# Limiting the Pool queue's outstanding indirect DMAs in the token scatter and the expert-output gather

A Trainium2 kernel in raw Bass, reviewed for correctness before it was run.

## The reference

~~~python
import numpy as np
import jax
import jax.numpy as jnp
def _softmax(x, axis=-1):
    return jax.nn.softmax(x, axis=axis)
def _gelu(x):
    return jax.nn.gelu(x, approximate=True)
def _silu(x):
    return jax.nn.silu(x)
def _sigmoid(x):
    return jax.nn.sigmoid(x)
def _layernorm(x, axis=-1, eps=1e-05):
    m = jnp.mean(x, axis=axis, keepdims=True)
    v = jnp.var(x, axis=axis, keepdims=True)
    return (x - m) / jnp.sqrt(v + eps)
def _scatter_add(tgt, idx, src, axis=0):
    return tgt.at[idx].add(src)
def _segment_sum(src, seg, n):
    return jax.ops.segment_sum(src, seg, n)
kernel_name = 'mk_seq_postln_d1_jaxref_r8_f89119'
def setup_inputs(seed: int=0):
    np.random.seed(seed)
    _w = jnp.asarray
    def _L0_attn_setup():
        import jax, jax.numpy as jnp
        import numpy as np
        from jax import lax
        B, T, D, H, K = (4, 256, 128, 512, 3)
        EPS = 1e-06
        def _rmsnorm(z, w):
            return z * lax.rsqrt(jnp.mean(z * z, axis=-1, keepdims=True) + EPS) * w
        key = jax.random.key(seed)
        ks = jax.random.split(key, 12)
        return {'x': jax.random.normal(ks[0], (B, T, D), jnp.float32), 'norm_w': jnp.ones((D,), jnp.float32), 'conv_w': jax.random.normal(ks[1], (D, 1, K), jnp.float32) * 0.1, 'conv_b': jax.random.normal(ks[2], (D,), jnp.float32) * 0.01, 'a': jnp.tanh(jax.random.normal(ks[3], (D,), jnp.float32)), 'b': jax.random.normal(ks[4], (D,), jnp.float32), 'mlp_norm_w': jnp.ones((D,), jnp.float32), 'w_gate': jax.random.normal(ks[5], (D, H), jnp.float32) * D ** (-0.5), 'b_gate': jnp.zeros((H,), jnp.float32), 'w_up': jax.random.normal(ks[6], (D, H), jnp.float32) * D ** (-0.5), 'b_up': jnp.zeros((H,), jnp.float32), 'w_down': jax.random.normal(ks[7], (H, D), jnp.float32) * H ** (-0.5), 'b_down': jnp.zeros((D,), jnp.float32)}
    _L0_attn_in = _L0_attn_setup()
    def _L0_ffn_setup():
        import jax, jax.numpy as jnp
        import numpy as np
        H = 128
        I = 88
        E = 64
        TOP_K = 8
        NG = 8
        TOPK_GROUP = 4
        N_SHARED = 2
        ROUTED_SCALE = 2.5
        S_I = I * N_SHARED
        def _route(x, gate_w, gate_bias):
            T = x.shape[0]
            logits = x @ gate_w.T
            scores = jax.nn.sigmoid(logits)
            scores_for_choice = scores + gate_bias[None, :]
            grp = scores_for_choice.reshape(T, NG, E // NG)
            group_scores = jnp.sum(jax.lax.top_k(grp, 2)[0], axis=-1)
            _, gidx = jax.lax.top_k(group_scores, TOPK_GROUP)
            gmask = jnp.zeros((T, NG), dtype=scores.dtype).at[jnp.arange(T)[:, None], gidx].set(1.0)
            emask = jnp.repeat(gmask, E // NG, axis=1)
            masked = jnp.where(emask > 0, scores_for_choice, 0.0)
            _, topk_idx = jax.lax.top_k(masked, TOP_K)
            topk_w = jnp.take_along_axis(scores, topk_idx, axis=1)
            topk_w = topk_w / (jnp.sum(topk_w, axis=-1, keepdims=True) + 1e-20)
            topk_w = topk_w * ROUTED_SCALE
            rw = jnp.zeros((T, E), dtype=scores.dtype).at[jnp.arange(T)[:, None], topk_idx].add(topk_w)
            return rw
        def _mlp(x, gw, uw, dw):
            return jax.nn.silu(x @ gw.T) * (x @ uw.T) @ dw.T
        key = jax.random.key(seed)
        ks = jax.random.split(key, 10)
        sc = 0.02
        return {'hidden_states': jax.random.normal(ks[0], (1, 128, H), dtype=jnp.float32), 'gate_w': sc * jax.random.normal(ks[1], (E, H), dtype=jnp.float32), 'gate_bias': sc * jax.random.normal(ks[2], (E,), dtype=jnp.float32), 'Wg': sc * jax.random.normal(ks[3], (E, I, H), dtype=jnp.float32), 'Wu': sc * jax.random.normal(ks[4], (E, I, H), dtype=jnp.float32), 'Wd': sc * jax.random.normal(ks[5], (E, H, I), dtype=jnp.float32), 'Sg': sc * jax.random.normal(ks[6], (S_I, H), dtype=jnp.float32), 'Su': sc * jax.random.normal(ks[7], (S_I, H), dtype=jnp.float32), 'Sd': sc * jax.random.normal(ks[8], (H, S_I), dtype=jnp.float32)}
    _L0_ffn_in = _L0_ffn_setup()
    _d = {'L0_attn_x': _L0_attn_in['x'], 'L0_attn_norm_w': _L0_attn_in['norm_w'], 'L0_attn_conv_w': _L0_attn_in['conv_w'], 'L0_attn_conv_b': _L0_attn_in['conv_b'], 'L0_attn_a': _L0_attn_in['a'], 'L0_attn_b': _L0_attn_in['b'], 'L0_attn_mlp_norm_w': _L0_attn_in['mlp_norm_w'], 'L0_attn_w_gate': _L0_attn_in['w_gate'], 'L0_attn_b_gate': _L0_attn_in['b_gate'], 'L0_attn_w_up': _L0_attn_in['w_up'], 'L0_attn_b_up': _L0_attn_in['b_up'], 'L0_attn_w_down': _L0_attn_in['w_down'], 'L0_attn_b_down': _L0_attn_in['b_down'], 'L0_ffn_gate_w': _L0_ffn_in['gate_w'], 'L0_ffn_gate_bias': _L0_ffn_in['gate_bias'], 'L0_ffn_Wg': _L0_ffn_in['Wg'], 'L0_ffn_Wu': _L0_ffn_in['Wu'], 'L0_ffn_Wd': _L0_ffn_in['Wd'], 'L0_ffn_Sg': _L0_ffn_in['Sg'], 'L0_ffn_Su': _L0_ffn_in['Su'], 'L0_ffn_Sd': _L0_ffn_in['Sd']}
    _x0 = _d['L0_attn_x']
    _d['L0_attn_x'] = jax.random.normal(jax.random.fold_in(jax.random.key(seed), 1), (4, 1024, 128), dtype=_x0.dtype)
    del _x0
    return _d
def reference(L0_attn_x, L0_attn_norm_w, L0_attn_conv_w, L0_attn_conv_b, L0_attn_a, L0_attn_b, L0_attn_mlp_norm_w, L0_attn_w_gate, L0_attn_b_gate, L0_attn_w_up, L0_attn_b_up, L0_attn_w_down, L0_attn_b_down, L0_ffn_gate_w, L0_ffn_gate_bias, L0_ffn_Wg, L0_ffn_Wu, L0_ffn_Wd, L0_ffn_Sg, L0_ffn_Su, L0_ffn_Sd):
    def _L0_attn_ref(x, norm_w, conv_w, conv_b, a, b, mlp_norm_w, w_gate, b_gate, w_up, b_up, w_down, b_down):
        import jax, jax.numpy as jnp
        import numpy as np
        from jax import lax
        B, T, D, H, K = (4, 256, 128, 512, 3)
        EPS = 1e-06
        def _rmsnorm(z, w):
            return z * lax.rsqrt(jnp.mean(z * z, axis=-1, keepdims=True) + EPS) * w
        y = _rmsnorm(x, norm_w)
        y_conv = lax.conv_general_dilated(y.transpose(0, 2, 1), conv_w, window_strides=(1,), padding=[(K // 2, K // 2)], dimension_numbers=('NCH', 'OIH', 'NCH'), feature_group_count=D) + conv_b[None, :, None]
        y_conv = y_conv.transpose(0, 2, 1)
        s = jnp.tanh(a)
        by = b * y
        def step(h, by_t):
            h = s * h + by_t
            return (h, h)
        _, y_ssm = lax.scan(step, jnp.zeros((x.shape[0], x.shape[2]), x.dtype), by.transpose(1, 0, 2))
        y_ssm = y_ssm.transpose(1, 0, 2)
        x = x + y_conv + y_ssm
        z = _rmsnorm(x, mlp_norm_w)
        h = jax.nn.silu(z @ w_gate + b_gate) * (z @ w_up + b_up)
        return x + h @ w_down + b_down
    def _L0_ffn_ref(hidden_states, gate_w, gate_bias, Wg, Wu, Wd, Sg, Su, Sd):
        import jax, jax.numpy as jnp
        import numpy as np
        H = 128
        I = 88
        E = 64
        TOP_K = 8
        NG = 8
        TOPK_GROUP = 4
        N_SHARED = 2
        ROUTED_SCALE = 2.5
        S_I = I * N_SHARED
        def _route(x, gate_w, gate_bias):
            T = x.shape[0]
            logits = x @ gate_w.T
            scores = jax.nn.sigmoid(logits)
            scores_for_choice = scores + gate_bias[None, :]
            grp = scores_for_choice.reshape(T, NG, E // NG)
            group_scores = jnp.sum(jax.lax.top_k(grp, 2)[0], axis=-1)
            _, gidx = jax.lax.top_k(group_scores, TOPK_GROUP)
            gmask = jnp.zeros((T, NG), dtype=scores.dtype).at[jnp.arange(T)[:, None], gidx].set(1.0)
            emask = jnp.repeat(gmask, E // NG, axis=1)
            masked = jnp.where(emask > 0, scores_for_choice, 0.0)
            _, topk_idx = jax.lax.top_k(masked, TOP_K)
            topk_w = jnp.take_along_axis(scores, topk_idx, axis=1)
            topk_w = topk_w / (jnp.sum(topk_w, axis=-1, keepdims=True) + 1e-20)
            topk_w = topk_w * ROUTED_SCALE
            rw = jnp.zeros((T, E), dtype=scores.dtype).at[jnp.arange(T)[:, None], topk_idx].add(topk_w)
            return rw
        def _mlp(x, gw, uw, dw):
            return jax.nn.silu(x @ gw.T) * (x @ uw.T) @ dw.T
        B, S, _ = hidden_states.shape
        x = hidden_states.reshape(B * S, H)
        rw = _route(x, gate_w, gate_bias)
        expert_out = jax.vmap(lambda gw_, uw_, dw_: _mlp(x, gw_, uw_, dw_))(Wg, Wu, Wd)
        routed = jnp.einsum('eth,te->th', expert_out, rw)
        shared = _mlp(x, Sg, Su, Sd)
        out = (routed + shared).reshape(B, S, H)
        return out
    x = L0_attn_x
    x = _layernorm(x + _L0_attn_ref(x, L0_attn_norm_w, L0_attn_conv_w, L0_attn_conv_b, L0_attn_a, L0_attn_b, L0_attn_mlp_norm_w, L0_attn_w_gate, L0_attn_b_gate, L0_attn_w_up, L0_attn_b_up, L0_attn_w_down, L0_attn_b_down), axis=-1)
    x = _layernorm(x + _L0_ffn_ref(x, L0_ffn_gate_w, L0_ffn_gate_bias, L0_ffn_Wg, L0_ffn_Wu, L0_ffn_Wd, L0_ffn_Sg, L0_ffn_Su, L0_ffn_Sd), axis=-1)
    return x
_drawn_inputs = setup_inputs
def setup_inputs(seed=0):
    import zlib
    import numpy as np
    out = dict(_drawn_inputs(seed))
    spreads = {'L0_attn_norm_w': (1.0, 0.2),
     'L0_attn_mlp_norm_w': (1.0, 0.2),
     'L0_attn_b_gate': (0.0, 0.302),
     'L0_attn_b_up': (0.0, 0.294),
     'L0_attn_b_down': (0.0, 0.1)}
    factors = {'L0_attn_conv_b': 8.0,
     'L0_ffn_gate_w': 8.0,
     'L0_ffn_gate_bias': 8.0,
     'L0_ffn_Wg': 8.0,
     'L0_ffn_Wu': 8.0,
     'L0_ffn_Wd': 8.0,
     'L0_ffn_Sg': 8.0,
     'L0_ffn_Su': 8.0,
     'L0_ffn_Sd': 8.0}
    for name, (base, spread) in spreads.items():
        noise = np.random.default_rng([zlib.crc32(name.encode()), seed]).standard_normal(out[name].shape)
        drawn = base * np.exp(spread * noise) if base else spread * noise
        out[name] = jnp.asarray(drawn.astype(out[name].dtype))
    for name, factor in factors.items():
        out[name] = (out[name] * factor).astype(out[name].dtype)
    return out
~~~

## The kernel before

This version passed the check below.

Parts that the change does not touch are left out, as marked.

~~~python
from contextlib import ExitStack
import concourse.bass as bass
from concourse import mybir
F32 = mybir.dt.float32
BF16 = mybir.dt.bfloat16
I32 = mybir.dt.int32
U32 = mybir.dt.uint32
ALU = mybir.AluOpType
ACT = mybir.ActivationFunctionType
AX_X = mybir.AxisListType.X
P = 128
NB = 4
T = 1024
NT = NB * T // P
C = 512
CT = C // P
NC = NB * T // C
SC = T // C
HID = 512
NM = HID // P
E = 64
I = 88
K = 8
NG = 8
EG = E // NG
TOPG = 4
SJ = 2
ROUTED_SCALE = 2.5
RMS_EPS = 1e-6
LN_EPS = 1e-5
BIG = 1e30
GONE = -3e38
FAR = float(1 << 20)
BATCHES = (3, 3, 2)
NBAT = len(BATCHES)
FIRST = [sum(BATCHES[:b]) for b in range(NBAT + 1)]
LAST = [f - 1 for f in FIRST[1:]]
EARLY = LAST[0]
ET = [n * CT * K + E for n in BATCHES]
ET0 = [sum(ET[:b]) for b in range(NBAT + 1)]
QUAD = 4
NQ = ET0[-1] // QUAD
Q0 = [e // QUAD for e in ET0]
UN = 4
SUM_AT = (17, 20, 23, 25)
SUMMED = len(SUM_AT) + 2
HALF = K // 2
ROUNDS = {0: (SUMMED - 2, 0), 1: (SUMMED - 2, HALF), 3: (SUMMED - 1, 0), 4: (SUMMED - 1, HALF)}
STATS = {2: (0, 1), 5: (2, 3), 6: (4, 5)}
WT = 2
assert SUMMED == NC - 2 and WT * UN // 2 == UN and SUM_AT[0] >= NT // WT
FILL_PARTS = 4
V_NORM, V_CW, V_CB, V_A, V_B, V_MN, V_BG, V_BU = 0, 1, 4, 5, 6, 7, 8, 8 + NM
NV = 8 + 2 * NM
M_LG, M_SS, M_YB = 0, 256, 264
H_RANK, H_CNT, H_END, H_START = 0, 256, 257, 320
OUT = [(c * CT, (c + 1) * CT) for c in range(NC - 1)] + [(t, t + 1) for t in range((NC - 1) * CT, NT)]
ROOTS = [(0, SUMMED * CT)] + OUT[SUMMED:]
GROUPS = ((0, 1), (1, 2), (2, 4), (4, NC))
def group_of(c):
    return max(g for g, (lo, hi) in enumerate(GROUPS) if lo <= c)
def batch_of(c):
    return max(b for b in range(NBAT) if FIRST[b] <= c)
def build(nc, x, vecs, w_gate, w_up, w_down, b_down, gate_wT, gate_bias, wgu, wd, sgu, sd, out, xs, os):
    with ExitStack() as ctx:
        def sb(name, shape, dt=F32):
            return ctx.enter_context(nc.sbuf_tensor(name, shape, dt))
        def psum(name, shape, dt=F32):
            return ctx.enter_context(nc.psum_tensor(name, shape, dt))
        def sem(name):
            return ctx.enter_context(nc.semaphore(name))
        wgu_sb = sb("wgu_sb", [P, E * 2 * I])
        wd_sb = sb("wd_sb", [I, E * P])
        mlpw_sb = sb("mlpw_sb", [P, 3 * HID])
        wgate_sb, wup_sb = mlpw_sb[:, 0:HID], mlpw_sb[:, HID:2 * HID]
        wdown_sb = mlpw_sb[:, 2 * HID:].rearrange("p (m d) -> p m d", d=P)
        bdown_sb = sb("bdown_sb", [P, P])
        gatew_sb = sb("gatew_sb", [P, E])
        gbias_sb = sb("gbias_sb", [P, E])
        sgu_sb = sb("sgu_sb", [P, 2, SJ, I])
        sd_sb = sb("sd_sb", [I, SJ, P])
        vec = sb("vec", [P, NV])
        tanh_a = sb("tanh_a", [P, 1])
        eps = sb("eps", [P, 2])
        ident = sb("ident", [P, P])
        ones = sb("ones", [P, P])
        ident_bf = sb("ident_bf", [E, E], BF16)
        ones_bf = sb("ones_bf", [P, P], BF16)
        before_bf = sb("before_bf", [P, P], BF16)
        lower_g = sb("lower_g", [P, NG, NG])
        iota_i = sb("iota_i", [E, max(ET)], I32)
        iota_f = sb("iota_f", [E, max(ET)])
        x_all = sb("x_all", [P, NT, P])
        x1r = sb("x1r", [P, NT, P])
        slots = sb("slots", [P, NT * K], U32)
        keys = sb("keys", [P, NT, K])
        wk = sb("wk", [P, NT * K])
        rw = sb("rw", [P, NT, E])
        key = sb("key", [P, NT, E])
        woff = sb("woff", [1, 2, ET0[-1]], I32)
        sel = sb("sel", [P, 4 * CT, E], BF16)
        ss1 = sb("ss1", [P, NT])
        root = sb("root", [P, 3, NT])
        inv = sb("inv", [P, 3, NT])
        nmean = sb("nmean", [P, NT])
        ycol = sb("ycol", [P, 1])
        stats = sb("stats", [P, CT, 6])
        mv = sb("mv", [P, NT, 2])
        group = sb("group", [P, 4, CT * NG])
        top = sb("top", [P, CT, K])
        wsum = sb("wsum", [P, 2, NT])
        ntile_i = sb("ntile_i", [E, 2], I32)
        ntile_bf = sb("ntile_bf", [E, 1], BF16)
        tile_end = sb("tile_end", [E, 1])
        start = sb("start", [P, E])
        ended = sb("ended", [E, max(ET)], BF16)
        arena = sb("arena", [P, 12288])
        used = [0]
        def cut(*shape):
            size = 1
            for s in shape:
                size *= s
            lo = used[0]
            used[0] += size
            assert used[0] <= 12288
            ap = arena[:, lo:lo + size]
            if len(shape) == 2:
                return ap.rearrange("p (a b) -> p a b", b=shape[1])
            if len(shape) == 4:
                return ap.rearrange("p (a b c d) -> p a b c d", b=shape[1], c=shape[2], d=shape[3])
            return ap
        score = cut(CT, E)
        choice = cut(CT, E)
        tab_a = cut(CT, E)
        tab_b = cut(CT, E)
        yr = cut(C)
        yT = cut(2, C + 2)
        scan = cut(2, C)
        x2T = cut(2, C)
        x2q = cut(C)
        diag = cut(C)
        zT = cut(C)
        sil = cut(2, C)
        h_sb = cut(NM, C)
        vr = cut(C)
        xq = cut(C)
        x1T = cut(C)
        used[0] = 0
        gbuf = cut(2, CT, K, P)
        xl = cut(4, QUAD * P)
        xg = cut(2, QUAD * P)
        hT = cut(2, QUAD * P)
        used[0] = 2 * CT * K * P
        x1Ts = cut(2, C)
        ssil = cut(SJ, C)
        hs = cut(SJ, C)
        egh = mlpw_sb[:, 0:4 * QUAD * I].rearrange("p (a b) -> p a b", b=QUAD * I)
        eg, eh = egh[:, 0:2, :], egh[:, 2:4, :]
        ol = sb("ol", [P, 4, QUAD * P])
        wtab = sb("wtab", [P, K * E])
        cst = sb("cst", [P, CT, 6])
        cmv = sb("cmv", [P, NT, 2])
        csd = sb("csd", [P, 3, NT])
        GU = psum("GU", [P, 4, 512])
        XT = psum("XT", [P, 512])
        HT = psum("HT", [P, 512])
        OT = psum("OT", [P, 512])
        MI = psum("MI", [P, 512])
        s_vec = sem("s_vec")
        s_bd = sem("s_bd")
        s_mlpw = sem("s_mlpw")
        s_shw = sem("s_shw")
        s_expw = sem("s_expw")
        d_x = [sem(f"d_x{c}") for c in range(NC)]
        s_zero = sem("s_zero")
        d_fill = [sem(f"d_fill{b}") for b in range(NBAT)]
        s_const = sem("s_const")
        s_cdve = sem("s_cdve")
        s_cact = sem("s_cact")
        dv = sem("dv")
        s_ss1 = sem("s_ss1")
        s_root1 = sem("s_root1")
        s_inv1 = sem("s_inv1")
        s_root2 = sem("s_root2")
        s_root3 = sem("s_root3")
        s_inv3 = sem("s_inv3")
        s_ycol = sem("s_ycol")
        s_yr = sem("s_yr")
        p_xT = sem("p_xT")
        p_yT = sem("p_yT")
        s_xb = sem("s_xb")
        s_xT = sem("s_xT")
        p_yb = sem("p_yb")
        s_yb = sem("s_yb")
        s_yT = sem("s_yT")
        s_x2 = sem("s_x2")
        s_sq2 = sem("s_sq2")
        p_ss2 = sem("p_ss2")
        s_diag = sem("s_diag")
        p_rs = sem("p_rs")
        s_z = sem("s_z")
        p_gu = sem("p_gu")
        s_sil = sem("s_sil")
        s_h = sem("s_h")
        p_dn = sem("p_dn")
        s_v = sem("s_v")
        s_mv = sem("s_mv")
        s_x1r = sem("s_x1r")
        p_x1 = sem("p_x1")
        s_x1T = sem("s_x1T")
        p_lg = sem("p_lg")
        s_sc = sem("s_sc")
        s_sel = sem("s_sel")
        p_rank = sem("p_rank")
        s_key = sem("s_key")
        s_nt = sem("s_nt")
        p_start = sem("p_start")
        s_slot = sem("s_slot")
        s_ended = sem("s_ended")
        p_erow = sem("p_erow")
        s_woff = sem("s_woff")
        p_x1s = sem("p_x1s")
        s_x1s = sem("s_x1s")
        p_sh = sem("p_sh")
        s_ssil = sem("s_ssil")
        s_sh = sem("s_sh")
        p_sd = sem("p_sd")
        s_res = sem("s_res")
        s_wk = sem("s_wk")
        d_scat = [sem(f"d_scat{b}") for b in range(NBAT)]
        d_ld = [sem(f"d_ld{r}") for r in range(4)]
        d_st = [sem(f"d_st{r}") for r in range(4)]
        d_gat = [sem(f"d_gat{c}") for c in range(NC - 1)]
        d_gat_half = [sem(f"d_gat_half{i}") for i in range(2 * CT)]
        p_tx = sem("p_tx")
        s_xg = sem("s_xg")
        p_eg = sem("p_eg")
        s_eg = sem("s_eg")
        s_eh = sem("s_eh")
        p_th = sem("p_th")
        s_ht = sem("s_ht")
        p_eo = sem("p_eo")
        s_eo = sem("s_eo")
        s_acc = sem("s_acc")
        s_cmv = sem("s_cmv")
        s_csd = sem("s_csd")
        s_ncmean = sem("s_ncmean")
        s_out_a = sem("s_out_a")
        s_out = sem("s_out")
        d_out = sem("d_out")
        xs_t = [a.rearrange("(n p) d -> p n d", p=P) for a in xs]
        os_t = [a.rearrange("(n p) d -> p n d", p=P) for a in os]
        x_t = x.rearrange("b (t p) d -> p (b t) d", p=P)
        out_t = out.rearrange("b (t p) d -> p (b t) d", p=P)
        def tiles(c):
            return range(c * CT, (c + 1) * CT)
        def span(c):
            return slice(c * CT, (c + 1) * CT)
        def ring(c):
            return slice(c % 4 * CT, (c % 4 + 1) * CT)
        def flat(ap):
            return ap.rearrange("p a b -> p (a b)")
        block = ctx.enter_context(nc.Block())
        @block.sync
        def _(sp):
            def load_x(c):
                sp.dma_start(x_all[:, span(c), :], x_t[:, span(c), :]).then_inc(d_x[c], 16)
            def fill(b, parts):
                n = ET[b] * P // parts
                for i in range(parts):
                    sp.dma_start(xs[b][i * n:(i + 1) * n, :].rearrange("(p n c) d -> p n (c d)", p=P, c=K),
                                 flat(ol[:, 0:2, :]).unsqueeze(1).to_broadcast([P, n // P // K, K * P])
                                 ).then_inc(d_fill[b], 16)
            sp.dma_start(vec[:, :], vecs).then_inc(s_vec, 16)
            load_x(0)
            load_x(1)
            sp.dma_start(bdown_sb[:, :], b_down.partition_broadcast(P)).then_inc(s_bd, 16)
            sp.dma_start(wgate_sb, w_gate).then_inc(s_mlpw, 16)
            sp.dma_start(wup_sb, w_up).then_inc(s_mlpw, 16)
            sp.dma_start(wdown_sb, w_down.rearrange("(m p) d -> p m d", p=P)).then_inc(s_mlpw, 16)
            for c in range(2, NC):
                load_x(c)
            sp.dma_start(gatew_sb[:, :], gate_wT).then_inc(s_shw, 16)
            sp.dma_start(gbias_sb[:, :], gate_bias.partition_broadcast(P)).then_inc(s_shw, 16)
            sp.dma_start(sgu_sb[:, :, :, :], sgu).then_inc(s_shw, 16)
            sp.dma_start(sd_sb[:, :, :], sd).then_inc(s_shw, 16)
            sp.wait_ge(s_zero, 1)
            fill(0, FILL_PARTS)
            sp.dma_start(wgu_sb[:, :], wgu).then_inc(s_expw, 16)
            sp.dma_start(wd_sb[:, :], wd).then_inc(s_expw, 16)
            for b in range(1, NBAT):
                fill(b, FILL_PARTS)
            def load(b, q, u):
                sp.dma_start(xl[:, u % 4, :].rearrange("p (t d) -> p t d", d=P),
                             xs_t[b][:, bass.ds(q * QUAD, QUAD), :]).then_inc(d_ld[u % 4], 16)
            def store(b, q, u):
                sp.wait_ge(s_eo, q + (Q0[b] + 1))
                sp.dma_start(os_t[b][:, bass.ds(q * QUAD, QUAD), :],
                             ol[:, u % 4, :].rearrange("p (t d) -> p t d", d=P)).then_inc(d_st[u % 4], 16)
            def load_next(q):
                if q + 4 < NQ:
                    b = max(i for i in range(NBAT) if Q0[i] <= q + 4)
                    if q + 4 == Q0[b]:
                        sp.wait_ge(d_scat[b], 16 * BATCHES[b] * CT * K)
                    sp.wait_ge(p_tx, q + 1)
                    load(b, q + 4 - Q0[b], q)
            def store_last(q):
                if q >= 3:
                    b = max(i for i in range(NBAT) if Q0[i] <= q - 3)
                    store(b, q - 3 - Q0[b], q + 1)
            sp.wait_ge(s_x1r, NC)
            sp.wait_ge(d_scat[0], 16 * BATCHES[0] * CT * K)
            for q in range(4):
                load(0, q, q)
            for b in range(NBAT):
                for q in range(Q0[b], Q0[b] + 4):
                    load_next(q)
                    store_last(q)
                with sp.Fori(1, (Q0[b + 1] - Q0[b]) // 4 - 1) as i:
                    for u in range(4):
                        sp.wait_ge(p_tx, i * 4 + (Q0[b] + u + 1))
                        load(b, i * 4 + (u + 4), u)
                        store(b, i * 4 + (u - 3), u + 1)
                for q in range(Q0[b + 1] - 4, Q0[b + 1]):
                    load_next(q)
                    store_last(q)
            for q in range(NQ, NQ + 3):
                store_last(q)
            for n, (lo, hi) in enumerate(OUT):
                if n < SUMMED:
                    sp.wait_ge(s_out_a, n + 1)
                else:
                    sp.wait_ge(s_out, n - SUMMED + 1)
                sp.dma_start(out_t[:, lo:hi, :], x_all[:, lo:hi, :]).then_inc(d_out, 16)
            sp.wait_ge(d_out, 16 * len(OUT))
        @block.gpsimd
        def _(pool):
            g = nc.gpsimd
            g.memset(ident[:, :], 0.0)
            g.memset(ones[:, :], 1.0)
            g.memset(ident_bf[:, :], 0.0)
            g.memset(ones_bf[:, :], 1.0)
            g.memset(before_bf[:, :], 1.0)
            g.memset(lower_g[:, :, :], 1.0).then_inc(s_const, 1)
            pool.wait_ge(s_const, 1)
            g.affine_select(out=ident[:, :], in_=ident[:, :], compare_op=ALU.not_equal, fill=1.0, base=0,
                            pattern=[[-1, P]], channel_multiplier=1)
            g.affine_select(out=ident_bf[:, :], in_=ident_bf[:, :], compare_op=ALU.not_equal, fill=1.0, base=0,
                            pattern=[[-1, E]], channel_multiplier=1)
            g.affine_select(out=before_bf[:, :], in_=before_bf[:, :], compare_op=ALU.is_gt, fill=0.0, base=0,
                            pattern=[[1, P]], channel_multiplier=-1)
            g.affine_select(out=lower_g[:, :, :], in_=lower_g[:, :, :], compare_op=ALU.is_gt, fill=0.0, base=0,
                            pattern=[[1, NG], [-1, NG]], channel_multiplier=0)
            g.iota(iota_i[:, :], pattern=[[1, max(ET)]], base=0, channel_multiplier=0).then_inc(s_const, 1)
            pool.wait_ge(s_bd, 16)
            for c in range(NC):
                pool.wait_ge(d_x[c], 16)
                g.tensor_tensor(x1r[:, span(c), :], x_all[:, span(c), :],
                                bdown_sb[:, :].unsqueeze(1).to_broadcast([P, CT, P]), ALU.add).then_inc(s_xb, 1)
            for b in range(NBAT):
                pool.wait_ge(s_x1r, FIRST[b + 1])
                pool.wait_ge(s_slot, b + 1)
                pool.wait_ge(d_fill[b], 16 * FILL_PARTS)
                for t in range(FIRST[b] * CT, FIRST[b + 1] * CT):
                    for k in range(K):
                        c = t * K + k
                        g.indirect_dma_start(
                            out=xs[b], out_offset=bass.IndirectOffsetOnAxis(ap=slots[:, c:c + 1], axis=0),
                            in_=x1r[:, t, :], in_offset=None).then_inc(d_scat[b], 16)
            def gather(c, i, k):
                col = (c * CT + i) * K + k
                return g.indirect_dma_start(
                    out=gbuf[:, c % 2, i, k, :], out_offset=None, in_=os[batch_of(c)],
                    in_offset=bass.IndirectOffsetOnAxis(ap=slots[:, col:col + 1], axis=0))
            for c in range(NC):
                b = batch_of(c)
                if c == FIRST[b]:
                    for r in range(4):
                        pool.wait_ge(d_st[r], 4 * Q0[b + 1])
                if c < NC - 1:
                    for k in range(K):
                        if c >= 2:
                            pool.wait_ge(s_acc, CT * K * (c - 2) + CT * (k + 1))
                        for i in range(CT):
                            gather(c, i, k).then_inc(d_gat[c], 16)
                else:
                    pool.wait_ge(s_acc, CT * K * (c - 1))
                    for i in range(CT):
                        for k in range(K):
                            gather(c, i, k).then_inc(d_gat_half[2 * i + k // HALF], 16)
        @block.tensor
        def _(pe):
            mm = nc.tensor.matmul
            tr = nc.tensor.transpose
            def transpose_x(k):
                pe.wait_ge(d_x[k], 16)
                if k >= 3:
                    pe.wait_ge(s_x1T, k - 2)
                elif k:
                    pe.wait_ge(s_xT, k)
                for i, t in enumerate(tiles(k)):
                    ins = tr(XT[:, i * P:(i + 1) * P], x_all[:, t, :], ident[:, :])
                ins.then_inc(p_xT, 1)
            def spread(c):
                pe.wait_ge(s_diag, c + 1)
                if c:
                    pe.wait_ge(s_h, NM * c - 1)
                mm(GU[:, 0, :], ones[:, :], diag, start=True, stop=True).then_inc(p_rs, 1)
            def transpose_y(k):
                pe.wait_ge(s_yr, k + 1)
                if k >= 2:
                    pe.wait_ge(s_v, k - 1)
                elif k:
                    pe.wait_ge(s_yT, k)
                for i in range(CT):
                    ins = tr(OT[:, i * P:(i + 1) * P], yr[:, i * P:(i + 1) * P], ident[:, :])
                ins.then_inc(p_yT, 1)
            def neighbour(k):
                if k < NC and k % SC < SC - 1:
                    pe.wait_ge(s_ycol, k // SC + 1)
                    if k >= 3:
                        pe.wait_ge(s_sc, k - 2)
                    mm(MI[:, M_YB:M_YB + 1], x_all[:, (k + 1) * CT, :], ycol[:, :], start=True,
                       stop=True).then_inc(p_yb, 1)
            def square_sums(k):
                pe.wait_ge(s_sq2, k + 1)
                if k >= 2:
                    pe.wait_ge(s_sc, k - 1)
                for i in range(CT):
                    ins = mm(MI[:, M_SS + i:M_SS + i + 1], x2q[:, i * P:(i + 1) * P], ones[:, 0:1], start=True,
                             stop=True)
                ins.then_inc(p_ss2, 1)
            def mlp_block(c, m):
                pe.wait_ge(s_z, c + 1)
                if m >= 2:
                    pe.wait_ge(s_h, NM * c + m - 1)
                mm(GU[:, 2 * (m % 2), :], wgate_sb[:, m * P:(m + 1) * P], zT, start=True, stop=True)
                mm(GU[:, 2 * (m % 2) + 1, :], wup_sb[:, m * P:(m + 1) * P], zT, start=True, stop=True).then_inc(p_gu, 1)
            def mlp_base(c):
                if c + 1 < NC:
                    pe.wait_ge(s_yT, c + 2)
                else:
                    pe.wait_ge(s_v, c)
                for i in range(CT):
                    tok = slice(i * P, (i + 1) * P)
                    mm(OT[:, tok], x2T[:, c % 2, tok], ident[:, :], start=(i == 0), stop=False, skip_group_check=True)
            def mlp_down(c, m):
                pe.wait_ge(s_h, NM * c + m + 1)
                for i in range(CT):
                    tok = slice(i * P, (i + 1) * P)
                    ins = mm(OT[:, tok], h_sb[:, m, tok], wdown_sb[:, m, :], start=False, stop=(m == NM - 1),
                             skip_group_check=True)
                if m == NM - 1:
                    ins.then_inc(p_dn, 1)
            def transpose_x1(c, k):
                pe.wait_ge(s_x1r, c + 1)
                if k < NC:
                    pe.wait_ge(s_xT, k + 1)
                else:
                    pe.wait_ge(s_x1T, c)
                for i, t in enumerate(tiles(c)):
                    ins = tr(XT[:, i * P:(i + 1) * P], x1r[:, t, :], ident[:, :])
                ins.then_inc(p_x1, 1)
            def logits(c):
                pe.wait_ge(s_x1T, c + 1)
                for i in range(CT):
                    ins = mm(MI[:, M_LG + i * E:M_LG + (i + 1) * E], x1T[:, i * P:(i + 1) * P], gatew_sb[:, :],
                             start=True, stop=True)
                ins.then_inc(p_lg, 1)
            def ranks(c):
                b = batch_of(c)
                pe.wait_ge(s_sel, c + 1)
                if c:
                    pe.wait_ge(s_key, c)
                if b and c == FIRST[b]:
                    pe.wait_ge(s_woff, b)
                for f in range(FIRST[b], c):
                    for t in range(f % 4 * CT, (f % 4 + 1) * CT):
                        mm(HT[:, 0:CT * E], ones_bf[:, :], sel[:, t, :].unsqueeze(1).to_broadcast([P, CT, E]),
                           start=(f == FIRST[b] and t % CT == 0), stop=False, skip_group_check=True)
                for i in range(CT - 1):
                    n = CT - 1 - i
                    mm(HT[:, (i + 1) * E:CT * E], ones_bf[:, :],
                       sel[:, c % 4 * CT + i, :].unsqueeze(1).to_broadcast([P, n, E]),
                       start=(c == FIRST[b] and i == 0), stop=False, skip_group_check=True)
                ins = mm(HT[:, 0:CT * E], before_bf[:, :], flat(sel[:, ring(c), :]), start=False, stop=True,
                         skip_group_check=True)
                if c in LAST:
                    n = BATCHES[b] * CT
                    for i in range(n):
                        t = (FIRST[b] * CT + i) % (4 * CT)
                        ins = mm(HT[0:E, H_CNT:H_CNT + 1], sel[:, t, :], ones_bf[:, 0:1], start=(i == 0),
                                 stop=(i == n - 1), skip_group_check=True)
                ins.then_inc(p_rank, 1)
            def starts(b):
                pe.wait_ge(s_nt, b + 1)
                mm(HT[:, H_START:H_START + E], ntile_bf[:, :].to_broadcast([E, P]), before_bf[0:E, 0:E], start=True,
                   stop=True)
                mm(HT[0:E, H_END:H_END + 1], before_bf[0:E, 0:E], ntile_bf[:, :], start=True, stop=False)
                mm(HT[0:E, H_END:H_END + 1], ident_bf[:, :], ntile_bf[:, :], start=False,
                   stop=True).then_inc(p_start, 1)
            def tile_experts(b):
                pe.wait_ge(s_ended, b + 1)
                mm(HT[0:1, 0:ET[b]], ones_bf[0:E, 0:1], ended[:, 0:ET[b]], start=True,
                   stop=True).then_inc(p_erow, 1)
            def step(k):
                front, mlp, route = k < NC, 1 <= k <= NC, 2 <= k < NC + 2
                c = k - 2
                if k == 0:
                    transpose_y(1)
                if k == 1:
                    pe.wait_ge(s_mlpw, 48)
                if k == 2:
                    pe.wait_ge(s_shw, 64)
                if mlp:
                    mlp_block(k - 1, 0)
                if route:
                    transpose_x1(c, k)
                if c == EARLY:
                    logits(c)
                if mlp:
                    mlp_block(k - 1, 1)
                if route and c != EARLY:
                    logits(c)
                if c >= 1 and c - 1 != EARLY:
                    ranks(c - 1)
                if mlp:
                    mlp_block(k - 1, 2)
                if c - 1 in LAST[1:]:
                    starts(batch_of(c - 1))
                if mlp:
                    mlp_block(k - 1, 3)
                    mlp_base(k - 1)
                neighbour(k + 1)
                if c == EARLY:
                    for m in range(NM // 2):
                        mlp_down(k - 1, m)
                    ranks(c)
                    starts(0)
                    for m in range(NM // 2, NM):
                        mlp_down(k - 1, m)
                if front:
                    square_sums(k)
                if mlp and c != EARLY:
                    for m in range(NM):
                        mlp_down(k - 1, m)
                if c - 1 in LAST:
                    tile_experts(batch_of(c - 1))
                if front:
                    spread(k)
                if k + 1 < NC:
                    transpose_x(k + 1)
                if k and k + 1 < NC:
                    transpose_y(k + 1)
            pe.wait_ge(s_const, 2)
            transpose_x(0)
            transpose_y(0)
            neighbour(0)
            for k in range(NC + 2):
                step(k)
            ranks(NC - 1)
            starts(NBAT - 1)
            def weight_starts(q, which, size):
                return nc.values_load_multi_w_load_instructions(
                    woff[0:1, which, bass.ds(q * QUAD, QUAD)], engines=[mybir.EngineType.PE],
                    min_val=0, max_val=(E - 1) * size,
                    skip_runtime_bounds_check_because="expert numbers are clamped to E - 1")[1]
            def is_at_least(q, n):
                return not isinstance(q, int) or q >= n
            def tr_x(q, u):
                pe.wait_ge(d_ld[u % 4], (q // 4 + 1) * 16 if isinstance(q, int) else (q - u) * 4 + 16 * (u // 4 + 1))
                if is_at_least(q, 1):
                    pe.wait_ge(s_xg, q)
                for i in range(QUAD):
                    ins = tr(XT[:, i * P:(i + 1) * P], xl[:, u % 4, i * P:(i + 1) * P], ident[:, :])
                ins.then_inc(p_tx, 1)
            def gate_up(q, u):
                at = weight_starts(q, 0, 2 * I)
                if isinstance(q, int) and q == NQ - 1:
                    pe.wait_ge(s_xg, NQ)
                for i in range(QUAD):
                    r = u % 2
                    ins = mm(GU[:, 2 * r + i // 2, (i % 2) * 2 * I:(i % 2 + 1) * 2 * I], xg[:, r, i * P:(i + 1) * P],
                             wgu_sb[:, bass.ds(at[i], 2 * I)], start=True, stop=True)
                ins.then_inc(p_eg, 1)
            def tr_h(q, u):
# ... lines 587 to 871 left out
        def _(dve):
# ... lines 873 to 996 left out
            def assign_slots(b):
                dve.wait_ge(p_start, b + 1)
                v.tensor_copy(tile_end[:, :], HT[0:E, H_END:H_END + 1])
                then(v.tensor_scalar(start[:, :], HT[:, H_START:H_START + E], float(P), -FAR, ALU.mult, ALU.add))
                lo, hi = FIRST[b] * CT, FIRST[b + 1] * CT
                then(v.tensor_tensor(key[:, lo:hi, :], key[:, lo:hi, :], bc(start[:, :].unsqueeze(1), P, hi - lo, E),
                                     ALU.add))
# ... lines 1004 to 1117 left out
            def add_round(c, k):
                if k == 0:
                    dve.wait_ge(d_gat[c], 16 * CT * K)
                else:
                    dve.wait_ge(s_acc, CT * K * c + CT * k)
# ... lines 1123 to 1215 left out
def kernel(**inputs):
# ... lines 1217 to 1240 left out
    aps = {n: nc.dram_tensor(n + "_dram", v.shape, mybir.dt.from_np(v.dtype), kind="ExternalInput").ap()
           for n, v in ins.items()}
    out = nc.dram_tensor("out_dram", (NB, T, P), F32, kind="ExternalOutput").ap()
    xs = [nc.dram_tensor(f"xs{b}_dram", (ET[b] * P, P), F32, kind="Internal").ap() for b in range(NBAT)]
    os = [nc.dram_tensor(f"os{b}_dram", (ET[b] * P, P), F32, kind="Internal").ap() for b in range(NBAT)]
# ... lines 1246 to 1249 left out
~~~

## The change

The change bounds how many indirect DMAs the Pool queue has outstanding at once. In the scatter of token rows into `xs`, after every `GROUP = 4` DMAs the Pool engine waits until the count on `d_scat[b]` corresponds to all but the newest four. In the gather from `os`, after each round of `CT` DMAs it waits until the count on `d_gat[c]` corresponds to the earlier rounds. Data flow, buffers and the final waits of the consumers stay as they were.

~~~diff
--- before.py
+++ after.py
@@ -49,8 +49,9 @@
 STATS = {2: (0, 1), 5: (2, 3), 6: (4, 5)}
 WT = 2
 assert SUMMED == NC - 2 and WT * UN // 2 == UN and SUM_AT[0] >= NT // WT
 FILL_PARTS = 4
+GROUP = 4
 V_NORM, V_CW, V_CB, V_A, V_B, V_MN, V_BG, V_BU = 0, 1, 4, 5, 6, 7, 8, 8 + NM
 NV = 8 + 2 * NM
 M_LG, M_SS, M_YB = 0, 256, 264
 H_RANK, H_CNT, H_END, H_START = 0, 256, 257, 320
@@ -366,8 +367,11 @@
                         c = t * K + k
                         g.indirect_dma_start(
                             out=xs[b], out_offset=bass.IndirectOffsetOnAxis(ap=slots[:, c:c + 1], axis=0),
                             in_=x1r[:, t, :], in_offset=None).then_inc(d_scat[b], 16)
+                        n = c + 1 - FIRST[b] * CT * K
+                        if n % GROUP == 0 and n > GROUP:
+                            pool.wait_ge(d_scat[b], 16 * (n - GROUP))
             def gather(c, i, k):
                 col = (c * CT + i) * K + k
                 return g.indirect_dma_start(
                     out=gbuf[:, c % 2, i, k, :], out_offset=None, in_=os[batch_of(c)],
@@ -382,8 +386,10 @@
                         if c >= 2:
                             pool.wait_ge(s_acc, CT * K * (c - 2) + CT * (k + 1))
                         for i in range(CT):
                             gather(c, i, k).then_inc(d_gat[c], 16)
+                        if k:
+                            pool.wait_ge(d_gat[c], 16 * CT * k)
                 else:
                     pool.wait_ge(s_acc, CT * K * (c - 1))
                     for i in range(CT):
                         for k in range(K):
~~~

## The check

The check is the build for the chip, then a run in the instruction-level simulator with its race detector on. The run must end, and the outputs must be finite and agree with the reference within bounds. The ways it can end:

A. it passes
B. a data race: two accesses to the same memory (SBUF, PSUM or DRAM) that nothing orders, a PSUM bank conflict among them
C. a semaphore race: a wait that different increments can meet, or an increment or clear that is not ordered with a wait and can change what the wait sees
D. deadlock or hang: instructions wait on each other for ever, whether the build finds the cycle, the simulator stops, or the run times out
E. NaN or inf turns up in an output or on the way
F. wrong values: finite, but they differ from the reference by more than the check allows
G. a read of memory that was never written or still holds another tile's data, or an access out of bounds
H. the build refuses the kernel: no space, an operand or instruction that the hardware rules do not allow, or a check of the builder such as low-precision accumulation
I. the chip stops the program with an error

## The review, before the run

The diff adds only Pool waits. No operand, shape, dtype or arithmetic changes, so the questions are progress, data ordering and what the semaphore counts mean.

**Progress.** In the scatter, `n` counts DMAs already issued in the batch. The wait at `n` asks for `16 * (n - GROUP)` and the DMAs issued so far will give `16 * n`. Batches 0 and 1 have 3·4·8 = 96 scatters, with waits at n = 8, 12, …, 96 for 64 … 1472 out of a total of 1536. Batch 2 has 64 scatters, and its last wait is for 960 of 1024. In the gather, round `k` has issued 4(k+1) DMAs and waits for 64k of 64(k+1); the last wait is for 448 of 512. Every threshold is reachable from DMAs already issued. The `s_acc` waits depend only on chunk `c - 2`, whose gathers finish without further help from Pool. There is no deadlock.

**Data ordering.** `x1r` and `slots` are guarded before the scatter by `pool.wait_ge(s_x1r, FIRST[b + 1])` and `pool.wait_ge(s_slot, b + 1)`. The fills of `xs` are guarded by `pool.wait_ge(d_fill[b], 16 * FILL_PARTS)`. SP loads `xs` only after the full `16 * BATCHES[b] * CT * K`. `gbuf` slots are reused after `s_acc`, and DVE reads after `dve.wait_ge(d_gat[c], 16 * CT * K)`, again the whole count. No consumer depends on the new waits, so values and finiteness should stay as before.

**Bounds and uninitialised reads.** Indices, `ET`, slot offsets and the `gbuf` layout are untouched. The last chunk keeps `d_gat_half` and gets no new wait. PSUM is not touched.

**Semaphore counts, the least trusted place.** `pool.wait_ge(d_scat[b], 16 * (n - GROUP))` is a partial wait on a semaphore that all scatters of the batch increment. At n = 8 in batch 0, eight DMAs are in flight, nothing orders their completions, and the threshold is 64 of a possible 128. The first four DMAs can meet it. So can eight DMAs with eight engine completions each, or DMAs 4 to 7 finishing before DMAs 0 to 3.

At n = 12 the threshold is 128 of 192. The earlier wait has not established which DMAs landed, so the ambiguity carries on. The gather has the same form: after round 1, `pool.wait_ge(d_gat[c], 16 * CT * k)` asks for 64 while eight gathers can supply 128.

The Trainium skill's "DMA: Bandwidth & Descriptors" page says exactly this: with two DMAs in flight on one semaphore, a threshold for the earlier one can be met partly by the later one's engine completions, so each in-flight slot needs its own semaphore. Being issued on one Pool queue does not settle it, because the same page says queue order does not give completion order.

The passing code avoids such a threshold throughout. It has `d_x[c]` per chunk, `d_ld` and `d_st` as four rings, and `d_gat_half` for halves of the last chunk. `s_mlpw` and `s_shw` are awaited only at their totals. `add_round` waits for the whole of `d_gat[c]` at k = 0, although gathers are issued round by round. The new waits are the first in the shown code that sit below the total of unordered DMA increments.

The waits protect no data, so the arithmetic would survive. A detector that checks semaphores as well as memory should still report that the wait has no unique set of increments. The first candidate is the scatter of batch 0 at n = 8. The one way to a pass is a detector that treats increments from one Pool queue as ordered, or ignores waits that guard no access; no line shown supports either.

Chances: A 0.21, B 0.02, C 0.72, D 0.02, E 0.003, F 0.007, G 0.005, H 0.01, I 0.005.

Forecast: C

## The result

The version failed with a semaphore race.

~~~text
SemaphoreRace: Pool (I-562) waits for semaphore $170 d_scat0 >= 64, which can be met by Pool (I-538) (incremented it to 16), Pool (I-541) (incremented it to 32), Pool (I-544) (incremented it to 48), Pool (I-547) (incremented it to 64) and also by Pool (I-550) (incremented it to 80), Pool (I-553) (incremented it to 96), Pool (I-556) (incremented it to 112), Pool (I-559) (incremented it to 128): on hardware the wait may pass after either.
~~~

## The repair

A later version passed the same check. Against the failing version:

~~~diff
--- before.py
+++ after.py
@@ -45,18 +45,19 @@
 SUM_AT = (17, 20, 23, 25)
 SUMMED = len(SUM_AT) + 2
 HALF = K // 2
 ROUNDS = {0: (SUMMED - 2, 0), 1: (SUMMED - 2, HALF), 3: (SUMMED - 1, 0), 4: (SUMMED - 1, HALF)}
 STATS = {2: (0, 1), 5: (2, 3), 6: (4, 5)}
 WT = 2
 assert SUMMED == NC - 2 and WT * UN // 2 == UN and SUM_AT[0] >= NT // WT
 FILL_PARTS = 4
 GROUP = 4
+assert K == 2 * GROUP and CT == GROUP
 V_NORM, V_CW, V_CB, V_A, V_B, V_MN, V_BG, V_BU = 0, 1, 4, 5, 6, 7, 8, 8 + NM
 NV = 8 + 2 * NM
 M_LG, M_SS, M_YB = 0, 256, 264
 H_RANK, H_CNT, H_END, H_START = 0, 256, 257, 320
 OUT = [(c * CT, (c + 1) * CT) for c in range(NC - 1)] + [(t, t + 1) for t in range((NC - 1) * CT, NT)]
 ROOTS = [(0, SUMMED * CT)] + OUT[SUMMED:]
 GROUPS = ((0, 1), (1, 2), (2, 4), (4, NC))
 def group_of(c):
     return max(g for g, (lo, hi) in enumerate(GROUPS) if lo <= c)
@@ -222,22 +223,22 @@
         s_woff = sem("s_woff")
         p_x1s = sem("p_x1s")
         s_x1s = sem("s_x1s")
         p_sh = sem("p_sh")
         s_ssil = sem("s_ssil")
         s_sh = sem("s_sh")
         p_sd = sem("p_sd")
         s_res = sem("s_res")
         s_wk = sem("s_wk")
-        d_scat = [sem(f"d_scat{b}") for b in range(NBAT)]
+        d_scat = [[sem(f"d_scat{b}_{i}") for i in range(2)] for b in range(NBAT)]
         d_ld = [sem(f"d_ld{r}") for r in range(4)]
         d_st = [sem(f"d_st{r}") for r in range(4)]
-        d_gat = [sem(f"d_gat{c}") for c in range(NC - 1)]
+        d_gat = [[sem(f"d_gat{c}_{i}") for i in range(2)] for c in range(NC - 1)]
         d_gat_half = [sem(f"d_gat_half{i}") for i in range(2 * CT)]
         p_tx = sem("p_tx")
         s_xg = sem("s_xg")
         p_eg = sem("p_eg")
         s_eg = sem("s_eg")
         s_eh = sem("s_eh")
         p_th = sem("p_th")
         s_ht = sem("s_ht")
         p_eo = sem("p_eo")
@@ -296,27 +297,29 @@
                              xs_t[b][:, bass.ds(q * QUAD, QUAD), :]).then_inc(d_ld[u % 4], 16)
             def store(b, q, u):
                 sp.wait_ge(s_eo, q + (Q0[b] + 1))
                 sp.dma_start(os_t[b][:, bass.ds(q * QUAD, QUAD), :],
                              ol[:, u % 4, :].rearrange("p (t d) -> p t d", d=P)).then_inc(d_st[u % 4], 16)
             def load_next(q):
                 if q + 4 < NQ:
                     b = max(i for i in range(NBAT) if Q0[i] <= q + 4)
                     if q + 4 == Q0[b]:
-                        sp.wait_ge(d_scat[b], 16 * BATCHES[b] * CT * K)
+                        for i in range(2):
+                            sp.wait_ge(d_scat[b][i], 8 * BATCHES[b] * CT * K)
                     sp.wait_ge(p_tx, q + 1)
                     load(b, q + 4 - Q0[b], q)
             def store_last(q):
                 if q >= 3:
                     b = max(i for i in range(NBAT) if Q0[i] <= q - 3)
                     store(b, q - 3 - Q0[b], q + 1)
             sp.wait_ge(s_x1r, NC)
-            sp.wait_ge(d_scat[0], 16 * BATCHES[0] * CT * K)
+            for i in range(2):
+                sp.wait_ge(d_scat[0][i], 8 * BATCHES[0] * CT * K)
             for q in range(4):
                 load(0, q, q)
             for b in range(NBAT):
                 for q in range(Q0[b], Q0[b] + 4):
                     load_next(q)
                     store_last(q)
                 with sp.Fori(1, (Q0[b + 1] - Q0[b]) // 4 - 1) as i:
                     for u in range(4):
                         sp.wait_ge(p_tx, i * 4 + (Q0[b] + u + 1))
@@ -361,40 +364,42 @@
             for b in range(NBAT):
                 pool.wait_ge(s_x1r, FIRST[b + 1])
                 pool.wait_ge(s_slot, b + 1)
                 pool.wait_ge(d_fill[b], 16 * FILL_PARTS)
                 for t in range(FIRST[b] * CT, FIRST[b + 1] * CT):
                     for k in range(K):
                         c = t * K + k
                         g.indirect_dma_start(
                             out=xs[b], out_offset=bass.IndirectOffsetOnAxis(ap=slots[:, c:c + 1], axis=0),
-                            in_=x1r[:, t, :], in_offset=None).then_inc(d_scat[b], 16)
-                        n = c + 1 - FIRST[b] * CT * K
-                        if n % GROUP == 0 and n > GROUP:
-                            pool.wait_ge(d_scat[b], 16 * (n - GROUP))
+                            in_=x1r[:, t, :], in_offset=None).then_inc(d_scat[b][k // GROUP], 16)
+                        n = t - FIRST[b] * CT
+                        if k == GROUP - 1 and n:
+                            pool.wait_ge(d_scat[b][1], 16 * GROUP * n)
+                        elif k == K - 1:
+                            pool.wait_ge(d_scat[b][0], 16 * GROUP * (n + 1))
             def gather(c, i, k):
                 col = (c * CT + i) * K + k
                 return g.indirect_dma_start(
                     out=gbuf[:, c % 2, i, k, :], out_offset=None, in_=os[batch_of(c)],
                     in_offset=bass.IndirectOffsetOnAxis(ap=slots[:, col:col + 1], axis=0))
             for c in range(NC):
                 b = batch_of(c)
                 if c == FIRST[b]:
                     for r in range(4):
                         pool.wait_ge(d_st[r], 4 * Q0[b + 1])
                 if c < NC - 1:
                     for k in range(K):
                         if c >= 2:
                             pool.wait_ge(s_acc, CT * K * (c - 2) + CT * (k + 1))
                         for i in range(CT):
-                            gather(c, i, k).then_inc(d_gat[c], 16)
+                            gather(c, i, k).then_inc(d_gat[c][k % 2], 16)
                         if k:
-                            pool.wait_ge(d_gat[c], 16 * CT * k)
+                            pool.wait_ge(d_gat[c][(k - 1) % 2], 16 * CT * ((k + 1) // 2))
                 else:
                     pool.wait_ge(s_acc, CT * K * (c - 1))
                     for i in range(CT):
                         for k in range(K):
                             gather(c, i, k).then_inc(d_gat_half[2 * i + k // HALF], 16)
         @block.tensor
         def _(pe):
             mm = nc.tensor.matmul
             tr = nc.tensor.transpose
@@ -1117,19 +1122,20 @@
                 then(v.tensor_scalar(wsum[:, 1, :], wsum[:, 1, :], ROUTED_SCALE, None, ALU.mult))
                 then(v.tensor_tensor(w, w, bc(wsum[:, 1, :].unsqueeze(2), P, NT, K), ALU.mult))
             def add_row(t, k):
                 c, i = t // CT, t % CT
                 v.scalar_tensor_tensor(
                     out=x_all[:, t, :], in0=gbuf[:, c % 2, i, k, :], scalar=wk[:, t * K + k:t * K + k + 1],
                     in1=x1r[:, t, :] if k == 0 else x_all[:, t, :], op0=ALU.mult, op1=ALU.add).then_inc(s_acc, 1)
             def add_round(c, k):
                 if k == 0:
-                    dve.wait_ge(d_gat[c], 16 * CT * K)
+                    for i in range(2):
+                        dve.wait_ge(d_gat[c][i], 8 * CT * K)
                 else:
                     dve.wait_ge(s_acc, CT * K * c + CT * k)
                 for t in tiles(c):
                     add_row(t, k)
             taken = [0]
             def mean_variance(which):
                 if taken[0]:
                     dve.wait_ge(s_cmv, taken[0])
                 taken[0] += 1
~~~

## Which parts matter

Each of these was run through the same check:

- only the part of the repair at lines 54 to 54 (from `V_NORM, V_CW, V_CB, V_A, V_B, V_MN, V_BG, V_BU = 0, 1, 4, 5, 6, 7, 8, `) of the failing version: failed with a semaphore race, as before
- the repair without its part at lines 54 to 54 (from `V_NORM, V_CW, V_CB, V_A, V_B, V_MN, V_BG, V_BU = 0, 1, 4, 5, 6, 7, 8, `) of the failing version: passed the check

## Why

The lines at fault are the two added waits: `pool.wait_ge(d_scat[b], 16 * (n - GROUP))` in the scatter and `pool.wait_ge(d_gat[c], 16 * CT * k)` in the gather. Each asks for part of the increments already issued on a semaphore that all those DMAs share.

The message fits the first scatter wait that executes. `d_scat0` belongs to batch 0, where `FIRST[0]` is 0, so `n` is `c + 1`. At `n` = 4 the condition `n > GROUP` is false. At `n` = 8, which is `t` = 0 and `k` = 7, the threshold is 16 · (8 − 4) = 64.

By then eight scatters have been issued, each with `.then_inc(d_scat[b], 16)`. Together they give 128, which matches the tool's list from 16 to 128. Pool issued all eight without waiting on any of them, so nothing orders their completions.

Issue order makes 64 look like "the first four have landed". The tool names the second set that gives 64: the increments listed as reaching 80, 96, 112 and 128, which come from the last four. The wait therefore does not establish which group finished.

The gather has the same form. After round 1 the wait asks for 64 while rounds 0 and 1 can supply 128. The tool reported only the scatter, and a version with the scatter alone repaired is not run.

The repair splits each semaphore in two and alternates groups between the halves. Scatters use `d_scat[b][k // GROUP]`.

- After `k` = 7 of the batch's tile number `n`, counted from 0, Pool waits for `16 * GROUP * (n + 1)` on half 0. Exactly `n + 1` groups of four have been issued there, so this is everything issued.
- After `k` = 3, Pool waits for `16 * GROUP * n` on half 1, where exactly `n` groups have been issued.

The next group of four on a half is issued only after Pool has passed the wait for all earlier groups on that half. Only one set can meet each wait.

The gather uses `d_gat[c][k % 2]`. After round 1 it waits for 64 on half 0, after round 2 for 64 on half 1, after round 3 for 128 on half 0, and after round 7 for 256 on half 0. Each is again the full amount issued on that half.

This cures the fault and does not merely hide it. The limit is kept: the older group must land before the next is issued, and the wait now proves it.

The changes at the readers follow from the split. SP waits for `8 * BATCHES[b] * CT * K` on each half, 768 for batch 0, from 48 scatters each. DVE waits for `8 * CT * K` = 256 on each half. Both are still whole totals.

The added `assert K == 2 * GROUP and CT == GROUP` plays no part. Alone it failed as before, and the repair without it passed. It records sizes that already hold.

The evidence does not settle whether the limit is needed. The version before the change passed without it.

## On a chip

On a chip the wait can indeed pass early: the Trainium skill's "DMA: Bandwidth & Descriptors" page says that a later DMA's engine completions can fill a shared count before an earlier DMA has landed. In the lines shown no data depends on these waits, since SP and DVE wait for the full totals, so the harm that follows from the code is a looser limit on outstanding DMAs and not wrong values. Whether a looser limit hurts anything is not shown.

## The review in hindsight

The review was right, and it named the wait that the tool reported. The deciding step was to compare the threshold with all increments already issued, instead of stopping at reachability: "At n = 8 in batch 0, eight DMAs are in flight, nothing orders their completions, and the threshold is 64 of a possible 128." It went on to name DMAs 4 to 7 finishing first, which is the alternative set in the message.

It also kept two questions apart. It closed data ordering through the readers' full-total waits, and it did not let that closure settle the semaphore question. It did not take the shared Pool queue as an ordering of completions, and it used the kernel's own habits, such as the `d_ld` and `d_st` rings, as the contrast.

There is one small gap. The review says the waits protect no data, but does not add that the limit they are meant to impose is itself not established: with 64 reached by a mix of completions, all eight scatters may still be unfinished.

## What to carry to other kernels

When a change adds a wait on a DMA semaphore, compare its threshold with every increment that may have been issued by then, not only with those it is meant for. If the threshold is lower and nothing orders the completions, different sets can meet it, even when one queue issued all the DMAs. To limit outstanding DMAs, alternate groups over separate semaphores so that each wait asks for everything issued so far on its own semaphore, issue nothing more on that semaphore before its wait has passed, and update the final readers' totals to match. As this run shows, a wait that guards no data in the lines shown can still be reported.
